# A change to a kernel

A Trainium2 kernel in raw Bass. Each change is traced through the code before it is run; then its result is given, and at the end why.

## The inputs

From the reference program:

~~~python
kernel_name = 'mk_seq_postln_d4_jaxref_r8_10c649'
~~~

The reference program's inputs, by name, type and shape:

~~~text
L0_attn_x: float32 [2, 512, 256]
L0_attn_wq: float32 [256, 256]
L0_attn_wk: float32 [256, 256]
L0_attn_wv: float32 [256, 256]
L0_attn_wu: float32 [256, 256]
L0_attn_wo: float32 [256, 256]
L0_ffn_Wg: float32 [8, 256, 256]
L0_ffn_Wu: float32 [8, 256, 256]
L0_ffn_Wd: float32 [8, 256, 256]
L0_ffn_Ga: float32 [2, 256, 64]
L0_ffn_Gb: float32 [2, 64, 256]
L0_ffn_Ua: float32 [2, 256, 64]
L0_ffn_Ub: float32 [2, 64, 256]
L0_ffn_Da: float32 [2, 256, 64]
L0_ffn_Db: float32 [2, 64, 256]
L0_ffn_Wr: float32 [256, 8]
L0_ffn_temperature: float32 [1]
L1_attn_w_q: float32 [256, 2048]
L1_attn_w_kv: float32 [256, 1024]
L1_attn_w_dense: float32 [2048, 256]
L1_ffn_wg: float32 [32, 256]
L1_ffn_w1: float32 [32, 256, 96]
L1_ffn_v1: float32 [32, 256, 96]
L1_ffn_w2: float32 [32, 96, 256]
L2_attn_W_kvD: float32 [64, 256]
L2_attn_W_qD: float32 [64, 256]
L2_attn_W_kU: float32 [128, 64]
L2_attn_W_vU: float32 [256, 64]
L2_attn_W_qU: float32 [128, 64]
L2_attn_W_rk: float32 [128, 256]
L2_attn_W_rq: float32 [128, 64]
L2_attn_W_o: float32 [256, 256]
L2_ffn_w_up_q: int32 [1024, 256]
L2_ffn_w_up_scale: float32 [1024, 4]
L2_ffn_b_up: float32 [1024]
L2_ffn_w_up_lora_a: float32 [256, 16]
L2_ffn_w_up_lora_b: float32 [16, 1024]
L2_ffn_w_down_q: int32 [256, 1024]
L2_ffn_w_down_scale: float32 [256, 16]
L2_ffn_b_down: float32 [256]
L2_ffn_w_down_lora_a: float32 [1024, 16]
L2_ffn_w_down_lora_b: float32 [16, 256]
L3_attn_Wq: float32 [256, 2048]
L3_attn_Wk: float32 [256, 2048]
L3_attn_Wv: float32 [256, 2048]
L3_attn_Wo: float32 [2048, 256]
L3_attn_lambda_q1: float32 [64]
L3_attn_lambda_k1: float32 [64]
L3_attn_lambda_q2: float32 [64]
L3_attn_lambda_k2: float32 [64]
L3_attn_gn_weight: float32 [2048]
L3_attn_gn_bias: float32 [2048]
L3_ffn_w1: float32 [704, 256]
L3_ffn_w2: float32 [704, 256]
L3_ffn_w3: float32 [256, 704]
~~~

## The kernel

This version passes the check below. Parts that the changes do not touch are left out, as marked.

~~~python
import math
from contextlib import ExitStack
import concourse.bass as bass
from concourse import mybir
P = 128
F32 = mybir.dt.float32
BF16 = mybir.dt.bfloat16
I32 = mybir.dt.int32
F32R = mybir.dt.float32r
ALU = mybir.AluOpType
ACT = mybir.ActivationFunctionType
AX = mybir.AxisListType
D = 256
NT = 8
T = NT * P
DC = D // P
BATCH = 2
SEQ = T // BATCH
HALF = 512
QT = SEQ // P
# ... lines 21 to 26 left out
    def __init__(self, sem, base=0):
        self.sem, self.base, self.n = sem, base, 0
# ... lines 29 to 37 left out
class Stage:
    def __init__(self, nc, name):
        self.nc, self.name, self.stack = nc, name, ExitStack()
    def __enter__(self):
        self.stack.__enter__()
# ... lines 43 to 54 stand in the diff
        return self.nc.alloc_semaphore(f"{self.name}_{name}")
# ... lines 56 to 69 left out
            turn(n - 2 + slot, slot, False, True)
# ... lines 71 to 80 stand in the diff
        self.nc, self.env, self.out, self.whole, self.projected = nc, env, out, whole, projected
        self.parts, self.carried = parts, carried
        self.added = None if carried else st.sem("added")
        self.bank = env.bank[first_bank:first_bank + 4]
# ... lines 85 to 91 left out
        self.transposed, self.high_copied, self.whole_copied, self.feat_copied, self.stored = (
            st.sem(n) for n in ("transposed", "high_copied", "whole_copied", "feat_copied", "stored"))
# ... lines 94 to 99 stand in the diff
        by_vector = sum(t in self.VECTOR_TILES for t in range(tiles))
        if by_vector:
            eng.wait_ge(self.normed, by_vector)
        eng.wait_ge(self.normed_act, tiles - by_vector)
    def vector(self, dve):
        nc, env, x_tok = self.nc, self.env, self.env.x_tok
# ... lines 106 to 148 left out
        nc, env, x_tok = self.nc, self.env, self.env.x_tok
# ... lines 150 to 179 left out
    def tensor(self, pe, waiting=True):
        if self.out is None:
            for half in range(2):
                if half and waiting:
                    keep_busy(self.nc, self.env, self.bank[3], 6)
                self.wait_normed(pe, 4 * half + 4)
                for c in range(DC):
                    for i in range(4):
# ... lines 188 to 194 stand in the diff
            for q in range(NT // 2):
                self.wait_normed(sp, 2 * q + 2)
# ... lines 197 to 203 stand in the diff
        h_hi, h_lo = (st.sb(f"h_{n}", [P, SLOTS, T], F32R) for n in ("hi", "lo"))
        if not exact_w:
            w_hi, w_lo = (st.sb(f"w_{n}", [P, SLOTS, D], F32R) for n in ("hi", "lo"))
        h_high, w_high, h_split, w_split, used = (st.sem(n) for n in ("h_high", "w_high", "h_split", "w_split", "used"))
        projected = st.sem("projected")
# ... lines 209 to 215 stand in the diff
        @block.tensor
        def _(pe):
            def product(k, t):
                tok, slot, stop = slice(t * P, (t + 1) * P), k % SLOTS, t % 2 == 1 and k == nk - 1
                if exact_w:
                    nc.tensor.matmul(close.acc(t), h_hi[:, slot, tok], w[:, k], start=False, stop=False)
# ... lines 222 to 228 stand in the diff
            for k in range(nk - TAIL):
                if not exact_w:
# ... lines 231 to 255 left out
        def _(dve):
            for k in range(nk):
                wait_slot(dve, k)
                for half in range(2):
                    dve.wait_ge(h_high, 2 * k + half + 1)
                    nc.vector.tensor_tensor(h_lo[:, k % SLOTS, half_cols(half)], hidden[:, k, half_cols(half)],
                                            h_hi[:, k % SLOTS, half_cols(half)].bitcast(F32), ALU.subtract).then_inc(h_split, 1)
# ... lines 263 to 268 stand in the diff
                    nc.scalar.activation(w_hi[:, k % SLOTS], w[:, k, :], ACT.Copy).then_inc(w_high, 1)
                for half in range(2):
                    nc.scalar.activation(h_hi[:, k % SLOTS, half_cols(half)], hidden[:, k, half_cols(half)], ACT.Copy).then_inc(h_high, 1)
# ... lines 272 to 285 stand in the diff
    def place(self, top):
# ... lines 287 to 293 stand in the diff
class GoldenPrefetch(Prefetch):
    E, F, R, NL = 8, 256, 64, 2
    SHAPES = {"w_router": ([P, DC, E], F32), "temperature": ([P, 1], F32), "before": ([P, E, E], F32),
              "w_nat": ([P, 2, 2, DC, F], F32), "lora_at": ([P, 3, NL, D], F32), "lora_b": ([P, 3, NL, D], F32)}
    SEMS = ("small_loaded", "lora_loaded", "w_loaded0", "w_loaded1")
# ... lines 299 to 306 left out
        sp.dma_start(t["before"][:], src["const_before"]).then_inc(self.sem["small_loaded"], 16)
# ... lines 308 to 311 left out
class GroupedPrefetch(Prefetch):
    HPG, HD, GROUPS = 4, 128, 4
# ... lines 314 to 316 left out
    SEMS = ("w_loaded", "zeroed", "w_rounded", "w_split")
    def load(self, sp, g=0):
# ... lines 319 to 347 left out
class TopPrefetch(Prefetch):
    EG, F = 4, 96
    SHAPES = {"w_router": ([P, DC, 32], F32), "w_nat": ([P, 2, 2, DC, 4 * 96], F32)}
    SEMS = ("small_loaded", "w_loaded0", "w_loaded1")
# ... lines 352 to 363 left out
    SEMS = ("w_loaded", "table_loaded")
# ... lines 365 to 369 left out
class LatentContext(Prefetch):
    H, R, BLOCK = 1024, 16, 64
    HC = H // P
    SHAPES = {"ctx": ([P, DC, T], F32), "wo_t": ([P, DC, D], F32), "up_at": ([R, D], F32), "up_b": ([R, H], F32),
              "down_at": ([R, H], F32), "down_b": ([R, D], F32), "b_up": ([P, HC], F32), "b_down": ([P, D], F32)}
    SEMS = ("wo_loaded", "up_loaded", "small_loaded", "up_centred", "up_scaled", "up_lora_made")
    def up_parts(self):
        return self.env.x_raw[:, 0], self.env.x_raw[:, 1]
    def load(self, sp):
        src, t = self.env.src, self.t
        W = lambda n: src[f"L2_ffn_{n}"]
# ... lines 381 to 387 left out
        sp.dma_start(t["wo_t"][:], src["L2_attn_W_o"].rearrange("(c p) d -> p c d", p=P)).then_inc(self.sem["wo_loaded"], 16)
# ... lines 389 to 409 left out
    SEMS = ("w_loaded0", "w_loaded1", "zeroed", "w_rounded", "w_split")
# ... lines 411 to 431 left out
class TernaryPrefetch(Prefetch):
    H = 704
    HC = -(-H // P)
# ... lines 435 to 439 left out
    SEMS = ("w_loaded0", "w_loaded1", "w_loaded2", "filled", "summed", "total_made", "thr_made", "compared", "quantised")
    def place(self, top):
        super().place(top)
        self.nc.sbuf_top = top
        for i in (1, 2, 3):
            self.t[f"w{i}_t"] = self.nc.alloc_sbuf_tensor(f"{self.name}_w{i}_t", self.SHAPES[f"w{i}"][0], F32R, side="right")
# ... lines 446 to 471 left out
        raw, parts, above, thr = (self.t[k] for k in (f"w{i + 1}", f"w{i + 1}_t", "above", "thr"))
        raw, parts = raw[:, c], parts[:, c]
# ... lines 474 to 483 left out
    def load(self, sp):
        H, HC, LAST = self.H, self.HC, self.LAST
# ... lines 486 to 490 left out
def linear_attention(nc, env, pre, nxt):
    bank, x_tok, ident, src = env.bank, env.x_tok, env.ident, env.src
    HEADS, HD = 16, 16
    with Stage(nc, "linatt") as st:
# ... lines 495 to 497 left out
        wo_hi, wo_lo = (st.sb(f"wo_{n}", [P, DC, D], F32R) for n in ("hi", "lo"))
# ... lines 499 to 510 left out
        with ExitStack() as inner:
# ... lines 512 to 531 left out
            gated = sem("gated")
# ... lines 533 to 535 left out
            inverted, u_scaled, projected = sem("head_inverted"), sem("u_scaled"), sem("projected")
            acc = lambda t: bank[4 + t // 2][:, t % 2 * D:(t % 2 + 1) * D]
            close = Closing(nc, env, "fin0", st, env.out if env.last == 1 else None, True, projected)
# ... lines 539 to 541 left out
# ... lines 542 to 548 stand in the diff
# ... lines 549 to 703 left out
            def _(dve):
# ... lines 705 to 753 left out
                for t in (5, 6, 7):
                    gate(t)
# ... lines 756 to 761 stand in the diff
    steps.do(dve, nc.vector.tensor_copy(parts[:, :, :, 1], rest))
    steps.do(dve, nc.vector.tensor_tensor(rest, rest, parts[:, :, :, 1], ALU.subtract))
    nc.vector.tensor_copy(parts[:, :, :, 2], rest).then_inc(made, 1)
class GatedExperts:
    LAG = 3
    def __init__(self, nc, env, st, name, ch, groups, load_inc, wb_slots, scaled_slots, w_nat=None, w_loaded=None, parts=True):
        self.nc, self.env, self.CH, self.K, self.groups, self.load_inc = nc, env, ch, 2 * ch, groups, load_inc
# ... lines 769 to 773 left out
        self.gate = st.sb("gate", [P, 2, HALF])
# ... lines 775 to 788 left out
        self.gate_read, self.mult, self.weighted = st.sem("gate_read"), st.sem("mult"), st.sem("weighted")
        self.h_high, self.h_split, self.d_high, self.d_split = (st.sem(n) for n in ("h_high", "h_split", "d_high", "d_split"))
        self.used, self.acc_made = st.sem("used"), st.sem("acc_made")
        self.close = Closing(nc, env, name, st, None, True, self.acc_made, parts=parts, carried=False)
# ... lines 793 to 880 left out
        for half in range(2):
# ... lines 882 to 901 left out
        for half in range(2):
# ... lines 903 to 922 left out
        nc, env = self.nc, self.env
# ... lines 924 to 972 left out
def golden_experts(nc, env, pre, nxt):
    bank, x_feat, ident, src = env.bank, env.x_feat, env.ident, env.src
    E, F, R, NL = 8, 256, 64, 2
    FC = F // P
# ... lines 977 to 979 left out
    with Stage(nc, "golden") as st:
        w_router, temperature, before, lora_at, lora_b = (pre.t[n] for n in ("w_router", "temperature", "before", "lora_at", "lora_b"))
        small_loaded, lora_loaded = pre.sem["small_loaded"], pre.sem["lora_loaded"]
        inv_temp = st.sb("inv_temp", [P, 1])
        ge = GatedExperts(nc, env, st, "golden", FC, E, 32, 2, 4, pre.t["w_nat"], [pre.sem["w_loaded0"], pre.sem["w_loaded1"]])
        ge.wb_slot = lambda q: q // FC % 2
# ... lines 986 to 1002 left out
        sem = lambda n: nc.alloc_semaphore(f"golden_{n}")
# ... lines 1004 to 1006 left out
# ... lines 1007 to 1018 stand in the diff
# ... lines 1019 to 1048 left out
        def _(pool):
# ... lines 1050 to 1054 left out
            ge.pool_program(pool, down_chunk, wb_wait)
            if nxt:
                nxt.split(pool)
        @block.tensor
# ... lines 1059 to 1068 stand in the diff
                    for n, part in enumerate((b_hi, b_lo)):
# ... lines 1070 to 1092 left out
                    pe.wait_ge(rows_read, 2)
# ... lines 1094 to 1099 stand in the diff
                                 scale=inv_temp[:]).then_inc(inhibited, 1)
            for q in range(2):
                ge.split_high(act, q, 0, q)
            act.wait_ge(vec, 3)
            nc.scalar.activation(near[:], dist[:], ACT.Exp, scale=-1 / 0.1).then_inc(measured, 1)
# ... lines 1105 to 1118 left out
            ge.scalar_program(act, down_chunk, after)
        @block.vector
# ... lines 1121 to 1126 stand in the diff
            steps.do(dve, nc.vector.tensor_scalar(wide[:], inh[:], CENTER, None, ALU.subtract))
# ... lines 1128 to 1177 left out
            for i in range(3):
                dve.wait_ge(at_high, i + 1)
# ... lines 1180 to 1185 stand in the diff
        for kt, at in chunks:
# ... lines 1187 to 1190 left out
def grouped_attention(nc, env, pre, nxt):
    bank, x_feat, src = env.bank, env.x_feat, env.src
    HEADS, GROUPS, HD = 16, 4, 128
    HPG = HEADS // GROUPS
    UNITS = HPG * BATCH
    JOBS = HPG * 2 + 2 + 2
    SCALE = HD ** -0.5
    with Stage(nc, "gqa") as st:
        w_dense = st.sb("w_dense", [P, HEADS, D])
        ctx = st.sb("ctx", [P, HEADS, T])
# ... lines 1201 to 1203 left out
        with Stage(nc, "gqa_att") as at:
# ... lines 1205 to 1216 left out
            sem = lambda n: nc.alloc_semaphore(f"gqa_{n}")
            dense_loaded = sem("dense_loaded")
            proj_made, proj_high, proj_low = sem("proj_made"), sem("proj_high"), sem("proj_low")
            scores_made, maxed, exped = sem("scores_made"), sem("maxed"), sem("exped")
# ... lines 1221 to 1233 stand in the diff
                    pre.load(sp, i + 1)
                sp.wait_ge(dense_loaded, 16)
# ... lines 1236 to 1378 left out
            def _(dve):
# ... lines 1380 to 1430 left out
                    lower_projection(0, j)
# ... lines 1432 to 1437 stand in the diff
def top8_experts(nc, env, pre, nxt):
    bank, x_feat, ident, src = env.bank, env.x_feat, env.ident, env.src
    E, F = 32, 96
    EG = 4
    GROUPS = E // EG
    CH = EG * F // P
    with Stage(nc, "top8") as work:
        if True:
# ... lines 1446 to 1452 left out
            ge = GatedExperts(nc, env, work, "top8", CH, GROUPS, 64, CH, 2 * CH, pre.t["w_nat"],
# ... lines 1454 to 1456 left out
            sem = lambda n: nc.alloc_semaphore(f"top8_{n}")
            down_loaded = sem("down_loaded")
            rows_stored = sem("rows_stored")
# ... lines 1460 to 1469 stand in the diff
                def spread(q):
# ... lines 1471 to 1488 left out
            def _(pool):
                def wb_wait(pool, k, i, q):
                    pool.wait_ge(ge.wb_loaded[q % CH], i * 64 + (q // CH + 1) * 32)
                ge.pool_program(pool, down_chunk, wb_wait)
            @block.tensor
# ... lines 1494 to 1503 stand in the diff
                        for half in range(2):
# ... lines 1505 to 1509 left out
# ... lines 1510 to 1515 stand in the diff
# ... lines 1516 to 1524 left out
                ge.scalar_program(act, down_chunk, after)
            @block.vector
            def _(dve):
# ... lines 1528 to 1533 stand in the diff
# ... lines 1534 to 1552 left out
                def between(k, half):
                    if (k, half) == (0, 1):
# ... lines 1555 to 1560 stand in the diff
    HALF_HD = HD // 2
    PAIR = 2
    PAIRS = HEADS // PAIR
    PUNITS = PAIR * BATCH
    UNITS = PAIRS * PUNITS
# ... lines 1566 to 1573 left out
    W = lambda n: src[f"L2_attn_W_{n}"]
    with Stage(nc, "mla") as st:
        ctx = nxt.t["ctx"]
        with Stage(nc, "mla_att") as at:
# ... lines 1578 to 1582 left out
            parts = at.sb("parts", [P, 2, 2, 2, T], F32R)
# ... lines 1584 to 1603 left out
# ... lines 1604 to 1610 stand in the diff
# ... lines 1611 to 1800 left out
            def _(dve):
# ... lines 1802 to 1859 left out
# ... lines 1860 to 1865 stand in the diff
    W = lambda n: src[f"L2_ffn_{n}"]
    ctx, wo_t, down_at, down_b, b_up, b_down = (pre.t[n] for n in ("ctx", "wo_t", "down_at", "down_b", "b_up", "b_down"))
    with Stage(nc, "q4") as st:
        down_t = st.sb("down_t", [P, HC, D])
        hidden = st.sb("hidden", [P, HC, T])
        with Stage(nc, "q4_up") as up:
            ctx_hi, ctx_lo = (up.sb(f"ctx_{n}", [P, DC, T], F32R) for n in ("hi", "lo"))
            wo_hi, wo_lo = (up.sb(f"wo_{n}", [P, DC, D], F32R) for n in ("hi", "lo"))
            up_w = up.sb("up_w", [P, DC, H])
            up_hi, up_lo = (up.sb(f"up_{n}", [P, DC, H], F32R) for n in ("hi", "lo"))
            down_q = up.sb("down_q", [P, HC, D])
# ... lines 1877 to 1882 stand in the diff
            down_centred, down_scaled, down_lora_made, down_made, biased = (sem(n) for n in ("down_centred", "down_scaled", "down_lora_made", "down_made", "biased"))
# ... lines 1884 to 1896 stand in the diff
                    rows = W("w_down_scale").rearrange("(c j) d -> j c d", j=per)[j]
                    sp.dma_start(down_scale[j * BLOCK:(j + 1) * BLOCK], rows.partition_broadcast(BLOCK)).then_inc(down_loaded, 16)
                if nxt:
                    nxt.load(sp)
                close.sync(sp)
# ... lines 1902 to 1907 stand in the diff
# ... lines 1908 to 1915 left out
                pool.wait_ge(close.transposed, 4)
                nc.gpsimd.tensor_tensor(x_tok[:], x_tok[:], b_down[:].unsqueeze(1).to_broadcast([P, NT, D]), ALU.add).then_inc(biased, 1)
                if nxt:
# ... lines 1919 to 1935 stand in the diff
                    last = nc.tensor.matmul(bank[hc // 2][:, hc % 2 * D:(hc % 2 + 1) * D], down_at[:, hc * P:(hc + 1) * P], down_b[:],
                                            start=True, stop=True)
                    if hc % 2:
                        last.then_inc(down_lora_made, 1)
                close.tensor(pe, waiting=False)
                for j, (hc, half) in enumerate(jobs):
# ... lines 1942 to 1947 left out
                    if j == 2:
                        pe.wait_ge(close.low_made, 4)
# ... lines 1950 to 1953 left out
# ... lines 1954 to 1963 stand in the diff
                close.scalar(act)
                for j, (hc, half) in enumerate(jobs):
                    act.wait_ge(hidden_made, j + 1)
                    nc.scalar.activation(hidden[:, hc, half * HALF:(half + 1) * HALF], bank[4 + j % 4], ACT.Relu,
# ... lines 1968 to 1976 stand in the diff
                    dve.wait_ge(pre.sem["up_lora_made"], j + 1)
                    nc.vector.tensor_tensor(up_w[up_part(j)], bank[j], up_deq[up_part(j)], ALU.add).then_inc(up_made, 1)
                close.vector(dve)
                for j in range(4):
# ... lines 1981 to 1988 stand in the diff
    HD = 2 * DH
    LAMBDA_INIT = 0.8
    SCALE = 1.0 / math.sqrt(DH)
    PAIRS = HEADS // 2
    TURN = 4
    with Stage(nc, "diff") as st:
# ... lines 1995 to 2001 left out
        gn_loaded = st.sem("gn_loaded")
# ... lines 2003 to 2038 left out
        with Stage(nc, "diff_att") as at:
# ... lines 2040 to 2050 left out
            mixed = at.sb("mixed", [P, 2, QT, SEQ])
# ... lines 2052 to 2062 left out
            scores_made, maxed, exped = sem("scores_made"), sem("maxed"), sem("exped")
# ... lines 2064 to 2076 stand in the diff
                sp.dma_start(wo[:], src["L3_attn_Wo"].rearrange("(h p) n -> p h n", p=P)).then_inc(gn_loaded, 16)
                with sp.Fori(0, PAIRS - 1) as i:
                    for slot in range(2):
                        sp.wait_ge(q_made, i * TURN + (slot + 3))
# ... lines 2081 to 2288 left out
            def _(dve):
# ... lines 2290 to 2374 left out
                with dve.Fori(1, PAIRS - 1) as i:
                    turn(i, False, False)
# ... lines 2377 to 2382 stand in the diff
            w_hi, w_lo = (no.sb(f"w_{n}", [P, HEADS, D], F32R) for n in ("hi", "lo"))
            h_hi, h_lo = (no.sb(f"h_{n}", [P, 2, T], F32R) for n in ("hi", "lo"))
            w_scaled = no.sb("w_scaled", [P, 2, D])
            w_multiplied = no.sem("w_multiplied")
# ... lines 2387 to 2389 left out
            gn_read, cleared, shift_summed = no.sem("gn_read"), no.sem("cleared"), no.sem("shift_summed")
            TOTAL_AT = 4
            QUANTISED = (9, 11, 13, 15)
            shift_high, shift_low = no.sem("shift_high"), no.sem("shift_low")
            feat_made, h_high, h_low, used = no.sem("feat_made"), no.sem("h_high"), no.sem("h_low"), no.sem("used")
# ... lines 2395 to 2401 stand in the diff
                    if h:
# ... lines 2403 to 2408 stand in the diff
                shift(0)
# ... lines 2410 to 2428 left out
                        shift(h + 1)
# ... lines 2430 to 2435 stand in the diff
                    pool.wait_ge(cleared, 2)
# ... lines 2437 to 2440 left out
                for h in range(HEADS):
# ... lines 2442 to 2445 left out
                    if nxt and h in QUANTISED:
                        n = QUANTISED.index(h)
# ... lines 2448 to 2454 stand in the diff
                        n = 2 * h + half
# ... lines 2456 to 2461 left out
                        last.then_inc(feat_made, 1)
# ... lines 2463 to 2469 stand in the diff
                    if h + 1 < HEADS:
# ... lines 2471 to 2487 left out
                        last.then_inc(acc_made, 1)
# ... lines 2489 to 2494 stand in the diff
                def weights(h):
                    nc.scalar.activation(w_hi[:, h], wo[:, h], ACT.Copy, scale=gn[:, 0, h:h + 1]).then_inc(w_high, 1)
# ... lines 2497 to 2514 left out
                        nxt.sum_up(act, h - 1)
# ... lines 2516 to 2525 stand in the diff
    rows = lambda c: P if c < HC - 1 else LAST
    with Stage(nc, "tern") as st:
        w_in_t, w3_t = (pre.t["w1_t"], pre.t["w2_t"]), pre.t["w3_t"]
        gate = st.sb("gate", [P, 2, HALF])
# ... lines 2530 to 2544 stand in the diff
                    r = rows(hc)
# ... lines 2546 to 2568 stand in the diff
                    r = rows(hc)
# ... lines 2570 to 2577 stand in the diff
    env.golden = (1.0 / math.e, 0.5 - math.log(4.0 / 3.0), 0.5)
    env.src, env.out, env.last = src, out.rearrange("b s d -> (b s) d"), last
    with ExitStack() as keep:
        sb = lambda n, shape, dt=F32: keep.enter_context(nc.sbuf_tensor(n, shape, dt))
        env.x_tok = sb("x_tok", [P, NT, D])
        env.x_feat = sb("x_feat", [P, DC, T])
        start = nc.sbuf_base
        env.x_hi = sb("x_hi", [P, DC, T], F32R)
        env.x_lo = sb("x_lo", [P, DC, T], F32R)
        behind, nc.sbuf_base = nc.sbuf_base, start
        env.x_raw = nc.alloc_sbuf_tensor("x_raw", [P, 2, DC, T], F32)
        assert nc.sbuf_base == behind
        env.ident = sb("ident", [P, P])
        env.head_mask = sb("head_mask", [P, P])
        env.identb = sb("identb", [P, P], BF16)
        env.causal = sb("causal", [P, P], BF16)
        env.eps = sb("eps", [P, 1])
        env.blank = sb("blank", [P, HALF], BF16)
        env.psum = keep.enter_context(nc.psum_tensor("psum", [P, 8, 512], F32))
        env.bank = [env.psum[:, i, :] for i in range(8)]
        top = nc.sbuf_top
        sizes = [p.size() if p else 0 for p in PREFETCH] + [0]
        ahead = [p(nc, env, f"ahead{i}") if p else None for i, p in enumerate(PREFETCH)] + [None]
        for i, layer in enumerate(LAYERS[:last]):
            nxt = ahead[i + 1] if i + 1 < last else None
            if nxt:
                if i + 1 == len(LAYERS) - 1 or (i + 1) % 2 == 0:
                    nxt.place(top)
                else:
# ... lines 2607 to 2618 stand in the diff
# ... lines 2619 to 2632 left out
def layouts(inputs):
# ... lines 2634 to 2647 left out
    W = {n: t(f"L2_attn_W_{n}") for n in ("kvD", "qD", "kU", "vU", "qU", "rk", "rq")}
# ... lines 2649 to 2675 left out
~~~

## The check

Each version is built for the chip and then run in the instruction-level simulator with its race detector on. The run must end, and the outputs must be finite and agree with the reference within bounds. A version can fail by a data race, a semaphore race, a deadlock, NaN or inf, wrong values, a read of memory that it has not written, or a refusal by the build. The simulator fills memory that was never written with NaN and refuses most reads of bytes that still belong to an earlier tile.

## Change 1, to the kernel above

~~~diff
--- before.py
+++ after.py
@@ -43,12 +43,6 @@
         return self
     def __exit__(self, *a):
         return self.stack.__exit__(*a)
-    def block(self):
-        self.blocks = ExitStack()
-        self.stack.push(self.blocks)
-        return self.blocks.enter_context(self.nc.Block(no_gpsimd_drain=True))
-    def close_block(self):
-        self.blocks.close()
     def sb(self, name, shape, dt=F32):
         return self.stack.enter_context(self.nc.sbuf_tensor(f"{self.name}_{name}", shape, dt))
     def sem(self, name):
@@ -71,10 +65,13 @@
 def keep_busy(nc, env, bank, n):
     for _ in range(n):
         nc.tensor.matmul(bank, env.identb[:], env.blank[:], start=True, stop=True)
-def clear_rows(nc, env):
-    for b in range(4):
+def clear_rows(nc, env, rows=range(4)):
+    for b in rows:
         last = nc.tensor.matmul(env.bank[4 + b], env.identb[:], env.blank[:], start=True, stop=False)
     return last
+def settled(env, eng):
+    for signal, count in env.behind:
+        eng.wait_ge(signal, count)
 class Closing:
     VECTOR_TILES = (6, 7)
     def __init__(self, nc, env, name, st, out, whole, projected, first_bank=0, parts=True, carried=False):
@@ -94,6 +91,17 @@
         self.low_made = st.sem("low_made")
     def acc(self, t):
         return self.env.bank[4 + t // 2][:, t % 2 * D:(t % 2 + 1) * D]
+    def finished(self):
+        self.env.closed = self
+        if self.out is not None:
+            self.env.behind = ()
+        else:
+            self.env.behind = ((self.low_made, 4),) if self.parts else ((self.feat_copied, 2), (self.whole_copied, 2))
+    def wait_features(self, eng, half):
+        eng.wait_ge(self.feat_copied, half + 1)
+        eng.wait_ge(self.whole_copied, half + 1)
+    def wait_parts(self, eng, half):
+        eng.wait_ge(self.low_made, 2 * half + 2)
     def row(self, t):
         return self.acc(t) if self.carried else self.env.x_tok[:, t, :]
     def wait_normed(self, eng, tiles):
@@ -188,7 +196,7 @@
                         last = self.nc.tensor.transpose(self.bank[2 * half + c][:, i * P:(i + 1) * P],
                                                         self.env.x_tok[:, 4 * half + i, c * P:(c + 1) * P], self.env.ident[:])
                     last.then_inc(self.transposed, 1)
-            if waiting:
+            if waiting and not self.env.followed:
                 keep_busy(self.nc, self.env, self.env.bank[7], 8)
     def sync(self, sp):
         if self.out is not None:
@@ -197,7 +205,7 @@
                 sp.dma_start(self.out[2 * q * P:(2 * q + 2) * P, :].rearrange("(t p) d -> p t d", p=P),
                              self.env.x_tok[:, 2 * q:2 * q + 2, :]).then_inc(self.stored, 16)
             sp.wait_ge(self.stored, 16 * (NT // 2))
-def finish_layer(nc, env, name, nk, hidden, w, out=None, exact_w=False, whole=True, nxt=None, w_made=None):
+def finish_layer(nc, env, name, nk, hidden, w, out=None, exact_w=False, whole=True, nxt=None, w_made=None, early=False, quiet=None):
     bank = env.bank
     SLOTS = min(nk, 4)
     with Stage(nc, name) as st:
@@ -209,7 +217,7 @@
         close = Closing(nc, env, name, st, out, whole, projected)
         TAIL = min(nk, 3)
         half_cols = lambda half: slice(half * HALF, (half + 1) * HALF)
-        block = st.stack.enter_context(nc.Block(no_gpsimd_drain=True))
+        block = env.block
         def wait_slot(eng, k):
             if k >= SLOTS:
                 eng.wait_ge(used, k - SLOTS + 1)
@@ -222,7 +230,11 @@
                     return nc.tensor.matmul(close.acc(t), h_lo[:, slot, tok], w[:, k], start=False, stop=stop)
                 return product3(nc, close.acc(t), (h_hi[:, slot, tok], h_lo[:, slot, tok]), (w_hi[:, slot], w_lo[:, slot]),
                                 start=False, stop=stop)
-            keep_busy(nc, env, bank[0], 5)
+            if quiet:
+                pe.wait_ge(*quiet)
+            if not early:
+                keep_busy(nc, env, bank[0], 5)
+            settled(env, pe)
             clear_rows(nc, env)
             if w_made:
                 pe.wait_ge(*w_made)
@@ -263,6 +275,7 @@
             close.vector(dve)
         @block.scalar
         def _(act):
+            settled(env, act)
             for k in range(nk):
                 wait_slot(act, k)
                 if not exact_w:
@@ -272,14 +285,17 @@
             close.scalar(act)
         @block.sync
         def _(sp):
+            settled(env, sp)
             if nxt:
                 nxt.load(sp)
             close.sync(sp)
+        close.finished()
 class Prefetch:
     SHAPES = {}
     SEMS = ()
     def __init__(self, nc, env, name):
         self.nc, self.env, self.name = nc, env, name
+        self.sem = {n: nc.alloc_semaphore(f"{self.name}_{n}") for n in self.SEMS}
     @classmethod
     def size(cls):
         return sum(-(-4 * math.prod(shape[1:]) // 32) * 32 for shape, _ in cls.SHAPES.values())
@@ -287,7 +303,6 @@
         nc = self.nc
         nc.sbuf_top = top
         self.t = {n: nc.alloc_sbuf_tensor(f"{self.name}_{n}", shape, dt, side="right") for n, (shape, dt) in self.SHAPES.items()}
-        self.sem = {n: nc.alloc_semaphore(f"{self.name}_{n}") for n in self.SEMS}
         self.low = nc.sbuf_top
     def load(self, sp):
         pass
@@ -542,7 +557,7 @@
             rnorm_of = lambda t: rnorm[:, t * HEADS:(t + 1) * HEADS].unsqueeze(2).to_broadcast([P, HEADS, HD])
             half_norm = lambda half: slice(half * QT * HEADS, (half + 1) * QT * HEADS)
             half_cols = lambda half: slice(half * HALF, (half + 1) * HALF)
-            block = inner.enter_context(nc.Block(no_gpsimd_drain=True))
+            block = env.block
             @block.sync
             def _(sp):
                 feat = src["L0_attn_x_feat"].rearrange("(c p) t -> p c t", p=P)
@@ -756,6 +771,7 @@
                 lower(1)
                 dve.wait_ge(x_loaded, 16)
                 close.vector(dve)
+            close.finished()
 def split_in_three(steps, dve, nc, parts, value, rest, made):
     steps.do(dve, nc.vector.tensor_copy(parts[:, :, :, 0], value))
     steps.do(dve, nc.vector.tensor_tensor(rest, value, parts[:, :, :, 0], ALU.subtract))
@@ -1007,12 +1023,13 @@
         at_high, at_low, lora_made, merged = (sem(n) for n in ("at_high", "at_low", "lora_made", "merged"))
         b_high, b_low = sem("b_high"), sem("b_low")
         vec = sem("vec")
-        block = st.block()
+        block = env.block
         LORA_BANK = (5, 6, 7, 5, 6, 5)
         LOW_FIRST = (E - NL) * FC
         down_chunk = lambda k: down_w[:, ds(k + NL * FC)] if not isinstance(k, int) or k < LOW_FIRST else down_w[:, ds(k - LOW_FIRST)]
         @block.sync
         def _(sp):
+            settled(env, sp)
             sp.dma_start(down_w[:], wd.rearrange("e (c p) d -> p (e c) d", p=P)).then_inc(down_loaded, 16)
             for e in range(NL):
                 for part, w in enumerate((wg, wu)):
@@ -1059,10 +1076,13 @@
         def _(pe):
             pe.wait_ge(small_loaded, 48)
             for t in range(NT):
+                if env.closed and t % 4 == 0:
+                    env.closed.wait_features(pe, t // 4)
                 for c in range(DC):
                     last = nc.tensor.matmul(bank[4][:, t * E:(t + 1) * E], x_feat[:, c, t * P:(t + 1) * P],
                                             w_router[:, c, :], start=c == 0, stop=c == 1)
             last.then_inc(logits_made, 1)
+            settled(env, pe)
             def low_rank(job):
                 i, e = job // NL, job % NL
                 for c in range(DC):
@@ -1094,6 +1114,7 @@
             ge.tensor_program(pe, after)
         @block.scalar
         def _(act):
+            settled(env, act)
             act.wait_ge(vec, 1)
             act.wait_ge(logits_made, 1)
             nc.scalar.activation(inh[:].rearrange("p t e -> p (t e)"), bank[4][:, 0:NT * E], ACT.Sigmoid,
@@ -1121,6 +1142,7 @@
         def _(dve):
             steps = Steps(vec)
             bc = lambda a, n: a.unsqueeze(2).to_broadcast([P, NT, n])
+            settled(env, dve)
             dve.wait_ge(small_loaded, 48)
             steps.add(nc.vector.reciprocal(inv_temp[:], temperature[:]))
             dve.wait_ge(inhibited, 1)
@@ -1180,6 +1202,7 @@
                 low = at_parts[R:P, i]
                 nc.vector.tensor_tensor(low, lora_at[R:P, i], low.bitcast(F32), ALU.subtract).then_inc(at_low, 1)
             ge.vector_program(dve, between)
+        ge.close.finished()
 CAUSAL_BANKS = [(4, [(0, 0)]), (5, [(1, 0)]), (7, [(2, 0), (3, 2 * P)])]
 def causal_transposes(nc, env, probs, made):
     for b, chunks in CAUSAL_BANKS:
@@ -1221,13 +1244,14 @@
             inverted, probs_ready = sem("inverted"), sem("probs_ready")
             t_made, t_high_act, t_high_dve, t_low = sem("t_made"), sem("t_high_act"), sem("t_high_dve"), sem("t_low")
             ctx_made, ctx_read = sem("ctx_made"), sem("ctx_read")
-            block = at.stack.enter_context(nc.Block(no_gpsimd_drain=True))
+            block = env.block
             jobs = [("k", 0, 0), ("q", 0, 0), ("k", 0, 1), ("v", 0, 0), ("q", 0, 1), ("v", 0, 1)]
             jobs += [("q", h, half) for h in range(1, HPG) for half in range(2)]
             EARLY = 3
             job_bank = lambda j: bank[j] if j < EARLY else bank[(4, 5, 7)[j % 3]]
             @block.sync
             def _(sp):
+                settled(env, sp)
                 sp.dma_start(w_dense[:], src["L1_attn_w_dense"].rearrange("(h p) n -> p h n", p=P)).then_inc(dense_loaded, 16)
                 with sp.Fori(0, GROUPS - 1) as i:
                     sp.wait_ge(proj_made, i * JOBS + JOBS)
@@ -1432,6 +1456,7 @@
                 with dve.Fori(0, GROUPS - 1) as g:
                     group(g, False)
                 group(GROUPS - 1, True)
+            env.behind = ((ctx_read, GROUPS * UNITS), (dense_loaded, 16))
         if nxt:
             nc.sbuf_top = nxt.low
         finish_layer(nc, env, "fin2", HEADS, ctx, w_dense, out=env.out if env.last == 3 else None, nxt=nxt)
@@ -1460,10 +1485,11 @@
             logits_made = sem("logits_made")
             exped, weighed, rows_made, rows_read = sem("exped"), sem("weighed"), sem("rows_made"), sem("rows_read")
             vec = sem("vec")
-            block = work.block()
+            block = env.block
             down_chunk = lambda k: down_w[:, ds(k)]
             @block.sync
             def _(sp):
+                settled(env, sp)
                 sp.dma_start(down_w[:], src["L1_ffn_w2"].rearrange("e f d -> (e f) d").rearrange("(k p) d -> p k d", p=P)).then_inc(down_loaded, 16)
                 if nxt:
                     nxt.load(sp)
@@ -1494,10 +1520,13 @@
             def _(pe):
                 pe.wait_ge(small_loaded, 16)
                 for t in range(NT):
+                    if env.closed and t % 4 == 0:
+                        env.closed.wait_features(pe, t // 4)
                     for c in range(DC):
                         last = nc.tensor.matmul(bank[6][:, t * E:(t + 1) * E], x_feat[:, c, t * P:(t + 1) * P],
                                                 w_router[:, c, :], start=c == 0, stop=c == 1)
                 last.then_inc(logits_made, 1)
+                settled(env, pe)
                 def after(k):
                     if k == 1:
                         pe.wait_ge(weighed, 1)
@@ -1510,6 +1539,7 @@
                 ge.tensor_program(pe, after)
             @block.scalar
             def _(act):
+                settled(env, act)
                 for q in range(2):
                     ge.split_high(act, q, 0, q)
                 act.wait_ge(vec, 2)
@@ -1528,6 +1558,7 @@
                 steps = Steps(vec)
                 bc = lambda a: a.unsqueeze(2).to_broadcast([P, NT, E])
                 logits = bank[6][:, 0:NT * E].rearrange("p (t e) -> p t e", e=E)
+                settled(env, dve)
                 for q in range(2):
                     ge.split_low(dve, q, 0, q)
                 dve.wait_ge(logits_made, 1)
@@ -1555,6 +1586,7 @@
                         chosen()
                 normalised()
                 ge.vector_program(dve, between)
+            ge.close.finished()
 def latent_attention(nc, env, pre, nxt):
     bank, x_feat, ident, src = env.bank, env.x_feat, env.ident, env.src
     HEADS, HD, L = 16, 16, 64
@@ -1604,7 +1636,7 @@
             scores_made, maxed, exped = at.sem("scores_made"), at.sem("maxed"), at.sem("exped")
             t_made, t_read_act, t_read_dve = at.sem("t_made"), at.sem("t_read_act"), at.sem("t_read_dve")
             ctx_made, ctx_read, inverted = at.sem("ctx_made"), at.sem("ctx_read"), at.sem("inverted")
-            block = at.stack.enter_context(nc.Block(no_gpsimd_drain=True))
+            block = env.block
             place = lambda n: (n // PUNITS, n % PUNITS % 2, n % PUNITS // 2) if n >= PUNITS else (0, n // 2, n % 2)
             probs_slot = lambda b, j: 2 * j + b
             score = (bank[0][:, 0:P], bank[1][:, 0:2 * P], bank[0][:, P:SEQ], bank[2])
@@ -1860,6 +1892,9 @@
                 for k in range(UNITS - 2 * LAG, UNITS):
                     read_context(k)
                 context(PAIRS - 1, 1)
+            env.behind = ((ctx_read, BATCH * PAIRS),)
+            env.scored = (scores_made, UNITS * QT)
+            env.mixed = (ctx_read, BATCH * 4)
 def four_bit_ffn(nc, env, pre, nxt):
     bank, x_tok, src = env.bank, env.x_tok, env.src
     H, BLOCK, HC = pre.H, pre.BLOCK, pre.HC
@@ -1877,6 +1912,8 @@
             down_scale = up.sb("down_scale", [P, HC, D])
             sem = up.sem
             down_loaded = sem("down_loaded")
+            low_first = sem("low_first")
+            FREE_FIRST = (0, 1, 2, 3, 6, 7, 4, 5)
             ctx_high, wo_high, ctx_split, wo_split, projected = (
                 sem(n) for n in ("ctx_high", "wo_high", "ctx_split", "wo_split", "projected"))
             up_made, up_high, up_split = (sem(n) for n in ("up_made", "up_high", "up_split"))
@@ -1884,13 +1921,14 @@
             hidden_made, hidden_read = sem("hidden_made"), sem("hidden_read")
             close = Closing(nc, env, "fin4", up, None, False, projected, first_bank=4)
             acc = close.acc
-            block = up.block()
+            block = env.block
             up_part = lambda j: (slice(None), j // 2, slice(j % 2 * HALF, (j % 2 + 1) * HALF))
             down_part = lambda j: (slice(None), slice(2 * j, 2 * j + 2))
             flat = lambda a: a.rearrange("p c d -> p (c d)")
             jobs = [(hc, half) for hh in range(2) for half in range(2) for hc in range(4 * hh, 4 * hh + 4)]
             @block.sync
             def _(sp):
+                settled(env, sp)
                 sp.dma_start(down_q[:], W("w_down_q").rearrange("(c p) d -> p c d", p=P)).then_inc(down_loaded, 16)
                 per = P // BLOCK
                 for j in range(per):
@@ -1902,6 +1940,9 @@
             @block.gpsimd
             def _(pool):
                 for c in range(DC):
+                    if c == 1:
+                        pool.wait_ge(ctx_high, 1)
+                        nc.gpsimd.tensor_tensor(ctx_lo[:, 0], ctx[:, 0], ctx_hi[:, 0].bitcast(F32), ALU.subtract).then_inc(low_first, 1)
                     pool.wait_ge(wo_high, c + 1)
                     nc.gpsimd.tensor_tensor(wo_lo[:, c], wo_t[:, c], wo_hi[:, c].bitcast(F32), ALU.subtract).then_inc(wo_split, 1)
                 for j in range(4):
@@ -1919,17 +1960,23 @@
                     nxt.split(pool)
             @block.tensor
             def _(pe):
-                clear_rows(nc, env)
                 for c in range(DC):
-                    pe.wait_ge(ctx_split, c + 1)
+                    tiles = FREE_FIRST if c == 0 else range(NT)
+                    if c == 0:
+                        clear_rows(nc, env, (0, 1, 3))
+                        pe.wait_ge(low_first, 1)
+                    else:
+                        pe.wait_ge(ctx_split, 1)
                     pe.wait_ge(wo_split, c + 1)
-                for t in range(NT):
-                    tok = slice(t * P, (t + 1) * P)
-                    for c in range(DC):
+                    for t in tiles:
+                        tok = slice(t * P, (t + 1) * P)
+                        if c == 0 and t == FREE_FIRST[6]:
+                            settled(env, pe)
+                            clear_rows(nc, env, (2,))
                         last = product3(nc, acc(t), (ctx_hi[:, c, tok], ctx_lo[:, c, tok]), (wo_hi[:, c], wo_lo[:, c]), start=False,
                                         stop=t % 2 == 1 and c == DC - 1)
-                    if t % 2:
-                        last.then_inc(projected, 1)
+                        if c and t % 2:
+                            last.then_inc(projected, 1)
                 for hc in range(HC):
                     if hc % 2 == 0:
                         pe.wait_ge(up_made, hc // 2 + 1)
@@ -1954,10 +2001,14 @@
                     last.then_inc(hidden_made, 1)
             @block.scalar
             def _(act):
+                act.wait_ge(*env.scored)
+                act.wait_ge(*env.mixed)
                 act.wait_ge(pre.sem["wo_loaded"], 16)
-                for c in range(DC):
-                    nc.scalar.activation(ctx_hi[:, c], ctx[:, c], ACT.Copy).then_inc(ctx_high, 1)
-                    nc.scalar.activation(wo_hi[:, c], wo_t[:, c], ACT.Copy).then_inc(wo_high, 1)
+                nc.scalar.activation(wo_hi[:, 0], wo_t[:, 0], ACT.Copy).then_inc(wo_high, 1)
+                nc.scalar.activation(ctx_hi[:, 0], ctx[:, 0], ACT.Copy).then_inc(ctx_high, 1)
+                nc.scalar.activation(wo_hi[:, 1], wo_t[:, 1], ACT.Copy).then_inc(wo_high, 1)
+                settled(env, act)
+                nc.scalar.activation(ctx_hi[:, 1], ctx[:, 1], ACT.Copy).then_inc(ctx_high, 1)
                 for j in range(4):
                     act.wait_ge(up_made, j + 1)
                     nc.scalar.activation(up_hi[up_part(j)], up_w[up_part(j)], ACT.Copy).then_inc(up_high, 1)
@@ -1968,9 +2019,9 @@
                                          bias=b_up[:, hc:hc + 1]).then_inc(hidden_read, 1)
             @block.vector
             def _(dve):
-                for c in range(DC):
-                    dve.wait_ge(ctx_high, c + 1)
-                    nc.vector.tensor_tensor(ctx_lo[:, c], ctx[:, c], ctx_hi[:, c].bitcast(F32), ALU.subtract).then_inc(ctx_split, 1)
+                settled(env, dve)
+                dve.wait_ge(ctx_high, 2)
+                nc.vector.tensor_tensor(ctx_lo[:, 1], ctx[:, 1], ctx_hi[:, 1].bitcast(F32), ALU.subtract).then_inc(ctx_split, 1)
                 up_deq = pre.up_parts()[0]
                 dve.wait_ge(pre.sem["up_scaled"], 4)
                 for j in range(4):
@@ -1981,8 +2032,8 @@
                     dve.wait_ge(down_lora_made, j + 1)
                     dve.wait_ge(down_scaled, j + 1)
                     nc.vector.tensor_tensor(flat(down_t[down_part(j)]), bank[j], flat(down_q[down_part(j)]), ALU.add).then_inc(down_made, 1)
-            up.close_block()
-        finish_layer(nc, env, "fin5", HC, hidden, down_t, out=env.out if env.last == 6 else None, whole=False)
+            env.behind = ((hidden_read, len(jobs)), (down_made, 4), (biased, 1))
+        finish_layer(nc, env, "fin5", HC, hidden, down_t, out=env.out if env.last == 6 else None, whole=False, quiet=(down_made, 4))
 def differential_attention(nc, env, pre, nxt):
     bank, psum, x_feat, ident, src = env.bank, env.psum, env.x_feat, env.ident, env.src
     HEADS, DH = 16, 64
@@ -2064,13 +2115,14 @@
             inverted, ratioed, mixed_made = sem("inverted"), sem("ratioed"), sem("mixed_made")
             t_made, t_read = sem("t_made"), sem("t_read")
             ctx_made, ctx_read, stats_made = sem("ctx_made"), sem("ctx_read"), sem("stats_made")
-            block = at.stack.enter_context(nc.Block(no_gpsimd_drain=True))
+            block = env.block
             rows = [slice(0, DH), slice(DH, P)]
             k_bank = lambda unit: bank[4 + 2 * unit] if isinstance(unit, int) and unit < 2 else bank[7]
             q_bank = lambda unit: bank[5 + 2 * unit] if isinstance(unit, int) and unit < 2 else bank[7]
             v_bank = lambda job: bank[4 + job] if isinstance(job, int) and job < 2 else bank[7]
             @block.sync
             def _(sp):
+                settled(env, sp)
                 for i, n in enumerate(("q1", "k1", "q2", "k2")):
                     sp.dma_start(lam_in[i], src[f"L3_attn_lambda_{n}"].partition_broadcast(P)).then_inc(lam_loaded, 16)
                 sp.dma_start(gn_raw[:], src["L3_attn_gn"]).then_inc(gn_loaded, 16)
@@ -2377,6 +2429,8 @@
                 turn(PAIRS - 1, False, True)
                 read_context(PAIRS * TURN - 1, TURN - 1, HEADS - 1)
                 context_stats(PAIRS * TURN - 1, TURN - 1, HEADS - 1)
+            env.behind = ((stats_made, PAIRS * TURN), (gn_loaded, 32))
+            turned = (t_read, PAIRS * TURN * QT)
         if nxt:
             nc.sbuf_top = nxt.low
         with Stage(nc, "diff_norm") as no:
@@ -2395,7 +2449,7 @@
             w_high, w_split, acc_made = no.sem("w_high"), no.sem("w_split"), no.sem("acc_made")
             close = Closing(nc, env, "fin6", no, env.out if env.last == 7 else None, False, acc_made)
             acc = close.acc
-            block = no.block()
+            block = env.block
             @block.vector
             def _(dve):
                 def shift(h):
@@ -2403,6 +2457,7 @@
                         dve.wait_ge(shift_summed, h)
                     nc.vector.scalar_tensor_tensor(shift_row[:, h % 2], wo[:, h], gn[:, 1, h:h + 1], shift_row[:, 1 - h % 2], ALU.mult,
                                                    ALU.add).then_inc(shift_summed, 1)
+                settled(env, dve)
                 normalise_by_vector(1)
                 dve.wait_ge(cleared, 2)
                 dve.wait_ge(gn_read, 1)
@@ -2430,6 +2485,7 @@
                 close.vector(dve)
             @block.gpsimd
             def _(pool):
+                settled(env, pool)
                 nc.gpsimd.memset(ones[:].bitcast(F32), 1.0).then_inc(cleared, 1)
                 nc.gpsimd.memset(shift_row[:, 1], 0.0).then_inc(cleared, 1)
                 if nxt:
@@ -2448,7 +2504,6 @@
                         nxt.quantise(pool, n // DC, n % DC, n)
             @block.tensor
             def _(pe):
-                clear_rows(nc, env)
                 def transposes(h):
                     pe.wait_ge(normed, h + 1)
                     for half in range(2):
@@ -2463,7 +2518,10 @@
                 def product(h, t):
                     tok = slice(t * P, (t + 1) * P)
                     return product3(nc, acc(t), (h_hi[:, h % 2, tok], h_lo[:, h % 2, tok]), (w_hi[:, h], w_lo[:, h]), start=False, stop=False)
+                pe.wait_ge(*turned)
                 transposes(0)
+                settled(env, pe)
+                clear_rows(nc, env)
                 for h in range(HEADS):
                     if nxt and h == TOTAL_AT + 1:
                         pe.wait_ge(nxt.sem["thr_made"], 2)
@@ -2489,6 +2547,8 @@
                 close.tensor(pe)
             @block.scalar
             def _(act):
+                act.wait_ge(*turned)
+                act.wait_ge(gn_loaded, 32)
                 nc.scalar.activation(gn[:], gn_raw[:], ACT.Copy,
                                      scale=1.0 - LAMBDA_INIT).then_inc(gn_read, 1)
                 act.wait_ge(gn_read, 1)
@@ -2516,10 +2576,11 @@
                 close.scalar(act)
             @block.sync
             def _(sp):
+                settled(env, sp)
                 if nxt:
                     nxt.load(sp)
                 close.sync(sp)
-            no.close_block()
+            close.finished()
 def ternary_ffn(nc, env, pre, nxt):
     bank = env.bank
     H, HC, LAST = pre.H, pre.HC, pre.LAST
@@ -2530,15 +2591,16 @@
         hidden = st.sb("hidden", [P, HC, T])
         table = st.sb("table", [P, 1])
         with ExitStack() as inner:
-            sem = lambda n: inner.enter_context(nc.semaphore(f"tern_{n}"))
+            sem = lambda n: nc.alloc_semaphore(f"tern_{n}")
             x1_made, x2_made, gated, multiplied = sem("x1_made"), sem("x2_made"), sem("gated"), sem("multiplied")
-            block = inner.enter_context(nc.Block(no_gpsimd_drain=True))
+            block = env.block
             @block.gpsimd
             def _(pool):
                 for c in range(HC):
                     pre.quantise(pool, 2, c, 2 * DC + c)
             @block.vector
             def _(dve):
+                settled(env, dve)
                 nc.vector.memset(hidden[LAST:P, HC - 1, :], 0.0)
                 for j in range(2 * HC):
                     hc, half, s = j // 2, j % 2, j % 2
@@ -2546,23 +2608,26 @@
                     dve.wait_ge(gated, j + 1)
                     dve.wait_ge(x2_made, j + 1)
                     nc.vector.tensor_tensor(hidden[0:r, hc, half * HALF:(half + 1) * HALF], gate[0:r, s, :],
-                                            bank[4 + 2 * s + 1][0:r, :], ALU.mult).then_inc(multiplied, 1)
+                                            bank[2 * s + 1][0:r, :], ALU.mult).then_inc(multiplied, 1)
             @block.tensor
             def _(pe):
                 pe.wait_ge(pre.sem["quantised"], 2 * DC)
                 for j in range(2 * HC):
                     hc, half, s = j // 2, j % 2, j % 2
                     r = rows(hc)
+                    if j < 2:
+                        env.closed.wait_parts(pe, half)
                     if j >= 2:
                         pe.wait_ge(multiplied, j - 1)
                     for i, made in ((0, x1_made), (1, x2_made)):
                         for c in range(DC):
                             for n, part in enumerate((env.x_hi, env.x_lo)):
-                                last = nc.tensor.matmul(bank[4 + 2 * s + i][0:r, :], w_in_t[i][:, c, hc * P:hc * P + r],
+                                last = nc.tensor.matmul(bank[2 * s + i][0:r, :], w_in_t[i][:, c, hc * P:hc * P + r],
                                                         part[:, c, half * HALF:(half + 1) * HALF], start=c + n == 0, stop=c + n == 2)
                         last.then_inc(made, 1)
             @block.scalar
             def _(act):
+                settled(env, act)
                 nc.scalar.activation(table[:], env.eps[:], ACT.Sigmoid)
                 for j in range(2 * HC):
                     hc, s = j // 2, j % 2
@@ -2570,8 +2635,9 @@
                     act.wait_ge(x1_made, j + 1)
                     if j >= 2:
                         act.wait_ge(multiplied, j - 1)
-                    nc.scalar.activation(gate[0:r, s, :], bank[4 + 2 * s][0:r, :], ACT.Sigmoid, scale=-1.0).then_inc(gated, 1)
-        finish_layer(nc, env, "fin7", HC, hidden, w3_t, out=env.out if env.last == 8 else None, exact_w=True,
+                    nc.scalar.activation(gate[0:r, s, :], bank[2 * s][0:r, :], ACT.Sigmoid, scale=-1.0).then_inc(gated, 1)
+            env.behind = ((multiplied, 2 * HC),)
+        finish_layer(nc, env, "fin7", HC, hidden, w3_t, out=env.out if env.last == 8 else None, exact_w=True, early=True,
                      w_made=(pre.sem["quantised"], 2 * DC + HC))
 def program(nc, src, out, last=8):
     env = Env()
@@ -2607,12 +2673,20 @@
                     nxt.place(top - max(sizes[i], sizes[i + 2]))
             alive = [p.low for p in (ahead[i], nxt) if p and (p is not nxt or i + 1 not in LATE)]
             nc.sbuf_top = min(alive + [top])
-            with nc.cleanup_on_exit():
-                layer(nc, env, ahead[i], nxt)
+            env.followed = i + 1 < last and i + 1 not in OPENS
+            if i in OPENS:
+                group = keep.enter_context(ExitStack())
+                group.enter_context(nc.cleanup_on_exit())
+                env.block = group.enter_context(nc.Block(no_gpsimd_drain=True))
+                env.behind, env.closed = (), None
+            layer(nc, env, ahead[i], nxt)
+            if not env.followed:
+                group.close()
 LAYERS = [linear_attention, golden_experts, grouped_attention, top8_experts, latent_attention, four_bit_ffn, differential_attention,
           ternary_ffn]
 PREFETCH = [None, GoldenPrefetch, GroupedPrefetch, TopPrefetch, LatentPrefetch, LatentContext, DifferentialPrefetch, TernaryPrefetch]
 LATE = {3, 7}
+OPENS = {0, 2, 4, 6}
 LAST = 8
 def constants():
     import numpy as np
~~~

### Trace

1. Inventory, in diff order.
   - `Stage.block` and `close_block` go; `clear_rows` takes a bank list; `settled` waits on `env.behind`.
   - `Closing` gains `finished`, `wait_features` and `wait_parts`; the bank 7 warm-up is skipped when a layer follows in the same group.
   - `finish_layer` uses `env.block`, with `quiet`, `early` and settled PE, ACT and SP.
   - Prefetch semaphores move to `__init__`.
   - Linear, golden, grouped, top8 and latent layers share blocks. Golden logits go to bank 4 and top8 logits to bank 6, both before `settled`.
   - Four-bit splits its c=0 projection off early, with `low_first` and `FREE_FIRST`.
   - Diff norm starts head 0 after `turned`. Ternary moves to banks 0-3.
   - `program` opens a block at layers 0, 2, 4, 6.

2. Which waits replace the block boundaries? Pairs are (0,1), (2,3), (4,5), (6,7). `group.close()` runs when `followed` is false, after layers 1, 3, 5, 7, or at `last`. `env.behind` is reset at each opening, so no wait names a semaphore of a cleaned group. Prefetch semaphores live outside the cleanup. `finish_layer` refers to `env.block`. Ternary semaphores become `alloc_semaphore`, so leaving `inner` does not release them under the running block. The names and lifetimes agree.

3. Golden logits: can bank 4 still hold a row being read? The preceding `close.tensor` on PE executes `self.wait_normed(pe, 4 * half + 4)` for both halves, so 8 tiles are normalised before PE leaves it. Its transposes use banks 0-3. Bank 4 has therefore been consumed. Before t=0 PE waits `feat_copied` 1 and `whole_copied` 1; before t=4 it waits 2 and 2. That covers tiles 0-3 and 4-7 of `x_feat`. The increments are left out, but the passing layers use both counters. Top8 is the same with bank 6, rows 4 and 5. The dropped bank 7 warm-up removes a write only. After the logits, PE waits `low_made` 4 before using split features or banks 0-3.

4. `finish_layer` reuses freed SBUF for `h_hi`, `h_lo` and `w_hi`. ACT waits `settled` first, and DVE's first visible write of `h_lo` waits `h_high` 1, which ACT raises later. PE settles before clearing banks 4-7. Its five warm-up matmuls to bank 0 precede `settled`. In the grouped layer, PE has already issued context products, which depend on probabilities, so earlier score reads should be over; the bank assignment is left out. After four-bit, DVE reads `bank[0]` through `down_made`, but `quiet=(down_made, 4)` is waited before the warm-up. After ternary, `early=True` omits it. No visible bank 0 overlap remains.

5. Four-bit banks. `clear_rows(nc, env, (0, 1, 3))` clears banks 4, 5 and 7. The c=0 order 0,1,2,3,6,7 addresses banks 4,4,5,5,7,7. At t=4, equal to `FREE_FIRST[6]`, PE settles and clears bank 6, then handles 4 and 5. At c=1 all eight tiles accumulate with `start=False`. The stop condition is met only for odd tiles at c=1, and `projected` reaches 1,2,3,4 at tiles 1,3,5,7. No later start erases a sum: every bank is cleared once, before its first product.

6. Four-bit operands. ACT waits `scored`, then `mixed`, `BATCH * 4 = 8`. With 16 heads of width 16, chunk 0 contains heads 0-7, or four pairs over two batches: 8 matches. ACT writes `wo_hi[0]`, `ctx_hi[0]`, `wo_hi[1]`, then settles at 16 and writes `ctx_hi[1]`. Pool makes `wo_lo[0]` after `wo_high` 1, then `ctx_lo[0]` after `ctx_high` 1 and raises `low_first`, then `wo_lo[1]` after `wo_high` 2. DVE waits `ctx_high` 2 and raises `ctx_split` 1. PE waits exactly `low_first` 1, `wo_split` 1, then `ctx_split` 1 and `wo_split` 2. No cycle: ACT needs none of the new PE products. The new Pool subtraction reads only SBUF, which is legal.

7. Can early chunk 0 overwrite attention data? `down_t` takes 8 KiB and `hidden` 32 KiB, so `ctx_hi` spans 40-48 KiB from the stage base, `ctx_lo` 48-56 and `wo_hi` plus `wo_lo` 56-60. Latent `parts` is 32 KiB, after unseen buffers, and `scored` ends its score use. The early writes are 40-44, 48-52 and 56-60; the other halves wait for `ctx_read` 16. The exact overlay is left out, so this is the least certain access, though nothing printed contradicts it.

8. Four-bit exit: `hidden_read` 16 matches 8 chunks by 2 halves; `down_made` reaches 4; `biased` reaches 1. The order chains ACT, DVE and Pool before fin5 reuses the upper stage. SP's next prefetch load is settled behind latent attention.

9. Diff norm: Pool, DVE and SP settle on `stats_made` 32 and `gn_loaded` 32. The latter is two loads of 16. PE waits `turned`, then `transposes(0)` also waits `normed` 1, then it settles before clearing 4-7. ACT waits `turned` and the loads, but not `stats_made`. Does it read a late statistic or write `w_hi` over a live context operand? Its normalisation lines and the attention layout are left out; the printed lines show neither collision. This remains a risk, not a finding.

10. Ternary j=0 uses banks 0,1 and waits `low_made` 2; j=1 uses 2,3 and waits 4. The closing transposes use `2 * half + c`, exactly those pairs. At j=2, `multiplied` 1 protects banks 0,1. The last j=11 (HC=6) waits 10. The sigmoid, multiply and matmul all moved together. `multiplied` 12 then gates fin7, while accumulation uses 4-7. `low_made` 2 might be a mixed-producer threshold, but its increments are left out.

11. Remaining Pool starts in golden and top8 have no printed `settled`; their first waits are partly hidden. No printed write escapes order. The riskiest new access is the early `ctx_hi[:, 0]` write, closed visibly by `act.wait_ge(*env.scored)` and `act.wait_ge(*env.mixed)`. The forecast is a pass; a hidden overlay or Pool start would most likely appear as a data race.

Verdict before the run: it passes the check (chance of passing: 73 in 100).

### Result

The version passed the check. It also gave the right result on a Trainium2 chip.

## Why change 1 passed

A near version failed with a data race:

~~~text
PsumBankConflict: PSUM bank conflict (core 0): PE WRITE(psum) and the earlier DVE READ(psum) both use PSUM bank 0, partitions 0-31, and nothing orders them: the earlier instruction is DVE instruction #1066 and engine PE is only synchronized with DVE instructions through #1065.
Prior Instruction I-10480 : DVE TensorTensor wait:S[q4_up_down_scaled]>=1 out=[dt.float32@q4_down_t_set:[[2048, 128], [1, 512]]] in=[dt.float32@psum_set:[[4096, 128], [1, 512]], dt.float32@q4_up_down_q_set:[[2048, 128], [1, 512]]] op=AluOpType.add  update:S[q4_up_down_made]++1
[cut]
~~~

From that version to this one:

~~~diff
--- before.py
+++ after.py
@@ -206,5 +206,5 @@
                              self.env.x_tok[:, 2 * q:2 * q + 2, :]).then_inc(self.stored, 16)
             sp.wait_ge(self.stored, 16 * (NT // 2))
-def finish_layer(nc, env, name, nk, hidden, w, out=None, exact_w=False, whole=True, nxt=None, w_made=None, early=False):
+def finish_layer(nc, env, name, nk, hidden, w, out=None, exact_w=False, whole=True, nxt=None, w_made=None, early=False, quiet=None):
     bank = env.bank
     SLOTS = min(nk, 4)
@@ -231,4 +231,6 @@
                 return product3(nc, close.acc(t), (h_hi[:, slot, tok], h_lo[:, slot, tok]), (w_hi[:, slot], w_lo[:, slot]),
                                 start=False, stop=stop)
+            if quiet:
+                pe.wait_ge(*quiet)
             if not early:
                 keep_busy(nc, env, bank[0], 5)
@@ -2032,5 +2034,5 @@
                     nc.vector.tensor_tensor(flat(down_t[down_part(j)]), bank[j], flat(down_q[down_part(j)]), ALU.add).then_inc(down_made, 1)
             env.behind = ((hidden_read, len(jobs)), (down_made, 4), (biased, 1))
-        finish_layer(nc, env, "fin5", HC, hidden, down_t, out=env.out if env.last == 6 else None, whole=False)
+        finish_layer(nc, env, "fin5", HC, hidden, down_t, out=env.out if env.last == 6 else None, whole=False, quiet=(down_made, 4))
 def differential_attention(nc, env, pre, nxt):
     bank, psum, x_feat, ident, src = env.bank, env.psum, env.x_feat, env.ident, env.src
~~~

The easiest place to break is the entry to fin5. `finish_layer` begins its PE program with `keep_busy(nc, env, bank[0], 5)`, five matmuls that write bank 0, and `settled(env, pe)` stands only after them. In the four-bit layer DVE still reads `bank[j]` for j = 0 to 3 in the adds that make `down_t`. The kernel before the change protected this with `up.close_block()`, which ended the block before fin5. With one `env.block` for the group that boundary is gone, and `(down_made, 4)` in `env.behind` takes effect too late for the warm-up.

The line that keeps it right is `pe.wait_ge(*quiet)` with `quiet=(down_made, 4)`, ahead of `keep_busy`. DVE raises `down_made` once per add, so 4 means that all four bank reads are done.

The near version lacks exactly this argument and wait. Its message names a PE write against DVE #1066, the add from bank 0 that waits `q4_up_down_scaled` >= 1 and raises `q4_up_down_made`, so j = 0. PE was ordered only through #1065. The message does not name the PE instruction; it is likely the first warm-up matmul. The rule comes from the message, and the Trainium skill's PSUM page agrees: TensorE and VectorE must not access one bank and quadrant at once.

The trace in hindsight. Step 4 decided it: it names the DVE read through `down_made`, the bank 0 warm-up ahead of `settled`, and the `quiet` wait before it. The near version confirms that reading. 

Step 5 has a gap: PE runs `clear_rows(nc, env, (0, 1, 3))` on banks 4, 5 and 7 before any `settled`, and the step checks only accumulation, not late readers from latent attention. Those reader lines are left out.

Steps 3, 7, 9, 10 and 11 also lean on left-out lines. The pass shows that the checker found no fault at the overlays, the statistics or the Pool starts, and the chip run gave the right result; neither shows which hidden line orders them. Step 11 ranks `ctx_hi[:, 0]` as riskiest, though the near version broke at the warm-up.

To carry over. When a block boundary between two stages is replaced by semaphore waits, check, for each PSUM bank or buffer that another engine used in the stage before, that a wait covering that use stands before the engine's first conflicting access to it in the next stage, dummy warm-up matmuls into a PSUM bank included.
